# A change to a kernel

A Trainium2 kernel in raw Bass. Each change is traced through the code before it is run; then its result is given, and at the end why.

## The inputs

From the reference program:

~~~python
kernel_name = 'mk_decoder_preln_d1_seqx_r8_4acd30'
~~~

The reference program's inputs, by name, type and shape:

~~~text
x: float32 [32, 56, 256]
ctx_2048: float32 [32, 1500, 256]
mask_BxS2_ik0: int32 [32, 1500]
L0_attn_gamma: float32 [256]
L0_attn_Wq: float32 [256, 2048]
L0_attn_Wkv: float32 [256, 256]
L0_attn_Wo: float32 [2048, 256]
L0_xattn_Wq: float32 [256, 256]
L0_xattn_bq: float32 [256]
L0_xattn_Wk: float32 [256, 256]
L0_xattn_bk: float32 [256]
L0_xattn_Wv: float32 [256, 256]
L0_xattn_bv: float32 [256]
L0_xattn_Wo: float32 [256, 256]
L0_xattn_bo: float32 [256]
L0_xattn_ln_gamma: float32 [256]
L0_xattn_ln_beta: float32 [256]
L0_xattn_residual_scale: float32 []
L0_ffn_gate_w: float32 [1024, 256]
L0_ffn_gate_b: float32 [1024]
L0_ffn_val_w: float32 [1024, 256]
L0_ffn_val_b: float32 [1024]
L0_ffn_out_w: float32 [256, 1024]
L0_ffn_out_b: float32 [256]
~~~

## The kernel

This version passes the check below. Parts that the changes do not touch are left out, as marked.

~~~python
from contextlib import ExitStack
import numpy as np
import concourse.bass as bass
from concourse import mybir
from concourse.alu_op_type import AluOpType as ALU
F32 = mybir.dt.float32
F32R = mybir.dt.float32r
BF16 = mybir.dt.bfloat16
I32 = mybir.dt.int32
ACT = mybir.ActivationFunctionType
X = mybir.AxisListType.X
P = 128
BATCH, S, D = 32, 56, 256
T_CTX = 1500
DC = D // P
ROWS = 2 * S
PAIRS = BATCH // 2
AH, DH = 16, 128
XH, HD = 16, 16
HG, HJ = 4, 4
HR, HE = 4, 2
HID = 4 * D
EPS = 1e-5
GROUP = 4
GROUPS = BATCH // GROUP
GP = GROUP // 2
GR = GROUP * S
AU = AH // 2
SP = 64
RING = 3
TOTALS = (4, 8, 12)
N_EARLY = 8
N_LATE = 6
WEIGHTS_AT = 13
TILE = 125
CHUNK = 500
CT = CHUNK // TILE
BC = T_CTX // CHUNK
BT = T_CTX // TILE
PC = 2 * BC
PT = 2 * BT
# ... lines 42 to 49 stand in the diff
VW = 2 * HD
ROUND = 12582912.0
LIMIT_LO, LIMIT_HI = float(np.exp(-50.0)), float(np.exp(50.0))
def wait_apart(eng, sem, value, open_sem):
    if not isinstance(value, int):
        value = eng.to_reg(value)
    eng.wait_ge(open_sem, 1)
    eng.wait_ge(sem, value)
class Chain:
    def __init__(self, eng, sem, base=0):
        self.eng, self.sem, self.base, self.n = eng, sem, base, 0
    def inc(self, ins):
        self.n += 1
        ins.then_inc(self.sem, 1)
    def value(self):
        return self.base + self.n
    def wait(self):
        self.eng.wait_ge(self.sem, self.value())
    def __call__(self, ins):
        self.inc(ins)
        self.wait()
def block_a(nc, dram, keep, early):
    rows, queries, gate_q, val_q, out_q, w_scale = keep
    w_raw = early.raw
    ctx = ExitStack()
    with ctx:
        def sb(name, shape, dt=F32):
            return ctx.enter_context(nc.sbuf_tensor(name, shape, dt))
        def sem(name):
            return ctx.enter_context(nc.semaphore(name))
        w_q = sb("w_q", [P, DC, AH * DH])
        early.share(w_q[:, :, :].rearrange("p c n -> p (c n)"))
        w_kv = sb("w_kv", [P, DC, 2 * DH])
        w_oh = sb("w_oh", [P, AH, D], F32R)
        w_ol = sb("w_ol", [P, AH, D], F32R)
        w_xq = sb("w_xq", [P, DC, D])
        b_xq = sb("b_xq", [P, DC])
        gamma = sb("gamma", [P, DC])
        cos = sb("cos", [P, S])
        sin = sb("sin", [P, S])
        causal = sb("causal", [P, S])
        ident = sb("ident_a", [P, P])
        ones = sb("ones_a", [P, P])
        w_sum = sb("w_sum", [P, 3])
        w_inv = sb("w_inv", [P, 3])
        stats = sb("stats", [ROWS, PAIRS, 6])
        moments = sb("moments", [ROWS, PAIRS, 2])
# ... lines 97 to 175 left out
        half = AU // 2
        units = [("norm", 0), ("kv", 0)] + [("q", 0, u) for u in range(half)] + [("norm", 1)]
        units += [("q", 0, u) for u in range(half, AU)] + [("kv", 1)]
        for p in range(PAIRS):
            g, j = divmod(p, GP)
# ... lines 181 to 187 left out
            if p in TOTALS:
                units += [("total", TOTALS.index(p))]
# ... lines 190 to 220 left out
        def _(sp):
# ... lines 222 to 232 left out
            for first, last, raw in O_PARTS:
                sp.dma_start(raw.rearrange("p (h n) -> p h n", n=D),
                             dram["attn_Wo"].rearrange("(h p) n -> p h n", p=P)[:, first:last, :]).then_inc(wo_in, 16)
# ... lines 236 to 259 left out
        def _(pool):
# ... lines 261 to 301 left out
            for u in range(AU):
                sines(("q", 0, u))
                if u == half - 1:
                    power1(2)
            sines(("kv", 1))
            for p in range(PAIRS):
                g, j = divmod(p, GP)
# ... lines 309 to 329 left out
        def _(dve):
            chain = Chain(dve, step_a)
            def norm_stats(first, last):
                for p in range(first, last):
                    chain.inc(nc.vector.bn_stats(stats[:, p, :], rows[:, p, :]))
                chain.wait()
                for p in range(first, last):
                    chain.inc(nc.vector.bn_aggr(moments[:, p, :], stats[:, p, :]))
                chain.wait()
                nc.vector.tensor_scalar(var_eps[:, first:last], moments[:, first:last, 1], 1.0 + EPS, EPS * EPS,
# ... lines 340 to 413 left out
            def quantise(n, part):
# ... lines 415 to 418 left out
                elif part == 1:
# ... lines 420 to 426 left out
                elif part == 2:
# ... lines 428 to 440 left out
            for u in range(1, half):
# ... lines 442 to 445 left out
            for u in range(half, AU):
# ... lines 447 to 450 left out
            for p in range(PAIRS):
                g, j = divmod(p, GP)
# ... lines 453 to 489 left out
        def _(act):
# ... lines 491 to 512 left out
            def exps(p):
# ... lines 514 to 550 left out
            for u in range(AU):
                if u == half:
# ... lines 553 to 556 left out
            for p in range(PAIRS):
                g, j = divmod(p, GP)
# ... lines 559 to 563 left out
                exps(p)
                if p == PAIRS - 1:
                    early.split_high(nc, act, early_w_in, early_w_high, early_ctx_in[0], early_high)
# ... lines 567 to 590 left out
        def _(pe):
# ... lines 592 to 628 left out
            def scores(p):
                g, j = divmod(p, GP)
                wait_rotated(pe, ROT[("kv", g)])
                if p:
                    pe.wait_ge(scores_read, p)
                for u in range(AU):
                    wait_rotated(pe, ROT[("q", g, u)])
                    for b in range(2):
                        for h in range(2):
                            ins = nc.tensor.matmul(score_ps[SP * h:SP * h + SP, b, u * S:(u + 1) * S],
                                                   qT[g % 2][:, u, 2 * j + b, h, :], keyT[g % 2][:, 2 * j + b, :],
                                                   start=True, stop=True, skip_group_check=True)
                ins.then_inc(scores_done, 1)
# ... lines 642 to 650 left out
            def out_heads(p, k):
                g, j = divmod(p, GP)
# ... lines 653 to 661 left out
            def out_rows(p):
# ... lines 663 to 665 left out
                if p < PLAIN:
                    for first, last, raw in O_PARTS:
                        for h in range(first, last):
                            ins = nc.tensor.matmul(to[0:ROWS, 0:D], out_plain(h // AU)[:, h % AU, :],
                                                   raw[:, D * (h - first):D * (h - first + 1)], start=(h == 0),
# ... lines 671 to 711 left out
            for u in range(AU):
                if u == half:
# ... lines 714 to 718 left out
            for p in range(PAIRS):
                g, j = divmod(p, GP)
                more = [AU // 2 * j + k for k in range(AU // 2)] if g + 1 < GROUPS else []
                scores(p)
# ... lines 723 to 730 left out
                if p in TOTALS:
                    total(TOTALS.index(p))
# ... lines 733 to 771 left out
class Early:
    def __init__(self, sb):
# ... lines 774 to 782 left out
        self.top = sb("top", [TILE, BATCH, BT])
# ... lines 784 to 788 left out
    def share(self, room):
        n = 2 * DC * D
        self.w_f = room[:, 0:n].rearrange("p (k c n) -> p k c n", k=2, c=DC)
        self.mask_i = room[0:TILE, n:n + BATCH * BT].bitcast(I32).rearrange("p (b t) -> p b t", b=BATCH)
# ... lines 793 to 803 left out
    def split_high(self, nc, act, w_in, w_high, ctx_in, high_ready):
        act.wait_ge(w_in, 32)
        for k in range(2):
            nc.scalar.copy(self.w_h[:, k, :, :], self.w_f[:, k, :, :]).then_inc(w_high, 1)
        act.wait_ge(ctx_in, 16)
        for k in range(DC):
            nc.scalar.copy(self.high[:, k, :], self.ring(0)[:, k, :]).then_inc(high_ready, 1)
    def split_low(self, nc, pool, high_ready):
        for k in range(DC):
            pool.wait_ge(high_ready, k + 1)
            nc.gpsimd.tensor_tensor(self.low[:, k, :], self.ring(0)[:, k, :], self.high[:, k, :].bitcast(F32), ALU.subtract)
    def spread_queries(self, nc, pool, queries):
        for n in range(2):
            for k in range(DC):
                nc.gpsimd.tensor_tensor(
                    self.spread[n][:, k, :, :],
                    queries[:, k, n * S:(n + 1) * S].unsqueeze(1).to_broadcast([P, HE, S]),
                    self.head_of[:, :].unsqueeze(2).to_broadcast([P, HE, S]), ALU.mult)
    def set_up(self, nc, dve, chain, w_high, loaded):
        dve.wait_ge(w_high, 2)
        for k in range(2):
            nc.vector.tensor_tensor(self.w_l[:, k, :, :], self.w_f[:, k, :, :],
                                    self.w_h[:, k, :, :].bitcast(F32), ALU.subtract)
        dve.wait_ge(loaded, 16 * N_EARLY)
        chain(nc.vector.tensor_scalar(self.top[:, :, :], self.mask_i, 0.5, LIMIT_HI, ALU.is_gt, ALU.mult))
        chain.inc(nc.vector.tensor_scalar(self.top[:, :, :], self.top[:, :, :], LIMIT_LO, None, ALU.add))
        chain(nc.vector.tensor_scalar(self.res[:, :], self.res[:, :], 0.0, 0.3, ALU.max, ALU.min))
        chain.inc(nc.vector.tensor_scalar(self.b_xo[:, :], self.b_xo[:, :], self.res[:, 0:1], None, ALU.mult))
def block_b(nc, dram, out, keep, early):
    rows, queries, gate_q, val_q, out_q, w_scale = keep
    ctx = ExitStack()
    with ctx:
        def sb(name, shape, dt=F32):
            return ctx.enter_context(nc.sbuf_tensor(name, shape, dt))
        def sem(name):
            return ctx.enter_context(nc.semaphore(name))
        raw = [early.ring(0), early.ring(1), sb("raw2", [P, DC, CHUNK])]
        high = [early.high, sb("high1", [P, DC, CHUNK], F32R)]
        low = [early.low, sb("low1", [P, DC, CHUNK], F32R)]
        w_h, w_l, b_k, spread, top = early.w_h, early.w_l, early.b_k, early.spread, early.top
        head_of, ident_h, b_v, b_xo, res, part = early.head_of, early.ident_h, early.b_v, early.b_xo, early.res, early.part
        w_xo = sb("w_xo", [P, HG // 2, D])
        ln_gamma = sb("ln_gamma", [ROWS, D])
        ln_beta = sb("ln_beta", [ROWS, D])
        gate_b = sb("gate_b", [ROWS, HID])
        val_b = sb("val_b", [ROWS, HID])
# ... lines 850 to 856 stand in the diff
        delta = sb("delta", [ROWS, D])
        x3 = sb("x3", [ROWS, D])
        x3_bias = sb("x3_bias", [ROWS, D])
        z3 = sb("z3", [ROWS, D])
        stats = sb("stats_b", [ROWS, 6])
        moments = sb("moments_b", [ROWS, 2])
        var_eps = sb("var_eps_b", [ROWS, 1])
        rstd = sb("rstd_b", [ROWS, 1])
        minus_half = sb("minus_half_b", [ROWS, 1])
        amax = sb("amax", [ROWS, 2])
        spread3 = sb("spread3", [ROWS, 1])
        quant = sb("quant", [ROWS, 2])
        dequant = sb("dequant", [ROWS, 3])
        xq = sb("xq", [ROWS, D], BF16)
        xqT = sb("xqT", [P, DC, ROWS], BF16)
        gate = sb("gate", [ROWS, HID])
        sig = sb("sig", [ROWS, HID])
        hidden = sb("hidden", [ROWS, HID])
        hq = sb("hq", [ROWS, HID], BF16)
        hqT = sb("hqT", [P, HID // P, ROWS], BF16)
        y_out = sb("y_out", [ROWS, D])
        score_ps = ctx.enter_context(nc.psum_tensor("score_ps", [P, HR, 512], F32))
        proj_ps = [ctx.enter_context(nc.psum_tensor(f"proj_ps{n}", [P, 512], F32)) for n in range(2)]
        sum_ps = ctx.enter_context(nc.psum_tensor("sum_ps", [P, HG, S], F32))
        side_ps = ctx.enter_context(nc.psum_tensor("side_ps", [P, 512], F32))
        ctx_in = [sem(f"ctx_in{n}") for n in range(3)]
        late_in = sem("late_in")
        setup_p = sem("setup_p")
        high_ready = sem("high_ready")
        low_ready = sem("low_ready")
        piece_ready = sem("piece_ready")
        keys_ready = sem("keys_ready")
        vals_ready = sem("vals_ready")
        spread_ready = sem("spread_ready")
        scores_ready = sem("scores_ready")
        exps_ready = sem("exps_ready")
        probs_ready = sem("probs_ready")
        probs_used = sem("probs_used")
        sums_read = sem("sums_read")
        tail_step = sem("tail_step")
        div_step = sem("div_step")
        side_ready = sem("side_ready")
        side_read = sem("side_read")
        heads_ready = sem("heads_ready")
        var_ready = sem("var_ready_b")
        rstd_ready = sem("rstd_ready_b")
# ... lines 903 to 911 left out
        LAST = PAIRS - 1
# ... lines 913 to 917 left out
        def up_ps(p, n):
            return score_ps[0:ROWS, n - 2, :] if p == LAST else side_ps[0:ROWS, :]
        block = ctx.enter_context(nc.Block())
        @block.sync
        def _(sp):
# ... lines 923 to 937 left out
            def body(i, first, last):
                for c in range(PC):
                    if last and c >= 3:
                        break
                    if PC * i + c:
                        sp.wait_ge(low_ready, DC * (PC * i + c))
                    load(c % 3, 2 * i + 1 + c // BC, c)
                if not first:
                    store(i - 1)
            body(0, True, False)
            for i in range(1, LAST):
                body(i, False, False)
            body(LAST, False, True)
            store(LAST)
            sp.wait_ge(out_stored, 16 * PAIRS)
        @block.gpsimd
        def _(pool):
# ... lines 955 to 968 left out
                        queries[:, k, n * S:(n + 1) * S].unsqueeze(1).to_broadcast([P, HE, S]),
                        head_of[:, :].unsqueeze(2).to_broadcast([P, HE, S]), ALU.mult).then_inc(spread_ready, 1)
            def add_beta(p):
                if p == 0:
                    pool.wait_ge(late_in, 16 * N_LATE)
                nc.gpsimd.tensor_tensor(rows[:, p, :], rows[:, p, :], ln_beta[:, :], ALU.add).then_inc(rows_ready, 1)
            def add_bias(p):
                pool.wait_ge(x3_ready, p + 1)
                nc.gpsimd.tensor_tensor(x3_bias[:, :], x3[:, :], out_b[:, :], ALU.add).then_inc(bias_ready, 1)
            def power(n):
                pool.wait_ge(var_ready, n + 1)
                nc.gpsimd.tensor_tensor(rstd[:, :], var_eps[:, :], minus_half[:, :], ALU.pow).then_inc(rstd_ready, 1)
            def body(i, first, last):
                for c in range(PC):
                    if not (last and c >= PC - 2):
                        pool.wait_ge(piece_ready, 4 * (PC * i + c + 1))
                        split_low(PC * i + c + 2, (c + 2) % 3, 2 * i + (c + 2) // 3 + 1, c % 2)
                    if c == 0 and not first:
                        pool.wait_ge(scores_ready, NT * i)
                        spread_queries(2 * i + 1, 1)
                    if c == 1 and not first:
                        power(2 * (i - 1))
                        power(2 * (i - 1) + 1)
                        add_bias(i - 1)
                    if c == 3:
                        add_beta(i)
                    if c == 3 and not last:
                        pool.wait_ge(scores_ready, NT * i + BN)
                        spread_queries(2 * i + 2, 0)
            split_low(1, 1, 1, 1)
            body(0, True, False)
            for i in range(1, LAST):
                body(i, False, False)
            body(LAST, False, True)
            power(2 * LAST)
            power(2 * LAST + 1)
            add_bias(LAST)
        @block.scalar
        def _(act):
            def split_high(ring, load_n, r, k):
                wait_chunk(act, ring, load_n)
                nc.scalar.copy(high[r][:, k, :], raw[ring][:, k, :]).then_inc(high_ready, 1)
            def keys_out(x, p, r):
                act.wait_ge(piece_ready, 4 * x + p + 1)
                nc.scalar.activation(keys[r][:, p, :], proj_ps[p][:, 0:CHUNK], ACT.Identity,
                                     bias=b_k[:, p:p + 1]).then_inc(keys_ready, 1)
# ... lines 1015 to 1022 stand in the diff
                act.wait_ge(gate_ready, 2 * p + k + 1)
# ... lines 1024 to 1041 stand in the diff
                keys_out(0, p, 0)
            body(0, True, False)
            for i in range(1, LAST):
                body(i, False, False)
            body(LAST, False, True)
            for k in range(2):
                gate_tanh(LAST, k)
        @block.vector
        def _(dve):
            def values_copy(x, q, r):
                dve.wait_ge(piece_ready, 4 * x + q + 3)
                nc.vector.tensor_copy(vals[r][:, 2 * q:2 * q + 2, :, 0:HD],
                                      proj_ps[q][0:TILE, :].rearrange("p (k h d) -> p k h d", k=2, d=HD))\
# ... lines 1055 to 1061 stand in the diff
            def read_sums(i, k):
                even, odd = sum_ps[:, 0::2, :], sum_ps[:, 1::2, :]
                chain = Chain(dve, div_step, DIVS * (2 * i + k))
                dve.wait_ge(probs_used, NT * i + BN * (k + 1))
                chain.inc(nc.vector.tensor_scalar(totals[:, k, :, :], odd, part[:, 0:1], None, ALU.mult))
                chain(nc.vector.tensor_scalar(sums[:, k, :, :], odd, part[:, 1:2], None, ALU.mult))
                chain.inc(nc.vector.scalar_tensor_tensor(totals[:, k, :, :], even, part[:, 1:2], totals[:, k, :, :],
                                                         ALU.mult, ALU.add))
                chain(nc.vector.scalar_tensor_tensor(sums[:, k, :, :], even, part[:, 0:1], sums[:, k, :, :],
                                                     ALU.mult, ALU.add))
                nc.vector.sem_inc(sums_read, 1)
                assert chain.n == READS
            def divide(p, k):
                chain = Chain(dve, div_step, DIVS * (2 * p + k) + READS)
                chain(nc.vector.stream_shuffle(totals[:, k, :, :].rearrange("p a s -> p (a s)"),
                                               totals[:, k, :, :].rearrange("p a s -> p (a s)"), SWAP))
                chain(nc.vector.reciprocal(totals[:, k, :, :], totals[:, k, :, :]))
                chain(nc.vector.tensor_tensor(sums[:, k, :, :], sums[:, k, :, :], totals[:, k, :, :], ALU.mult))
                assert READS + chain.n == DIVS
                nc.vector.tensor_tensor(heads[:, :, k, :], sums[:, k, :, :],
                                        b_v[:, :].unsqueeze(2).to_broadcast([P, HG // 2, S]), ALU.add)\
                  .then_inc(heads_ready, 1)
            def side(p, n):
                dve.wait_ge(side_ready, SIDES * p + n + 1)
            def tail_steps(p, first):
                chain = Chain(dve, tail_step, TAIL * p)
                def moments_of(src):
                    chain.inc(nc.vector.bn_stats(stats[:, :], src))
                    chain.wait()
                    chain(nc.vector.bn_aggr(moments[:, :], stats[:, :]))
                    nc.vector.tensor_scalar(var_eps[:, :], moments[:, 1:2], EPS, None, ALU.add).then_inc(var_ready, 1)
                def project():
                    side(p, 0)
                    nc.vector.scalar_tensor_tensor(delta[:, :], side_ps[0:ROWS, 0:D], res[:, 0:1], b_xo[:, :],
                                                   ALU.mult, ALU.add).then_inc(side_read, 1)
                    dve.wait_ge(side_read, SIDES * p + 1)
                    moments_of(delta[:, :])
                def add_delta():
                    chain(nc.vector.scalar_tensor_tensor(delta[:, :], delta[:, :], moments[:, 0:1], ln_gamma[:, :],
                                                         ALU.subtract, ALU.mult))
                    dve.wait_ge(rstd_ready, 2 * p + 1)
                    dve.wait_ge(rows_ready, p + 1)
                    nc.vector.scalar_tensor_tensor(x3[:, :], delta[:, :], rstd[:, 0:1], rows[:, p, :],
                                                   ALU.mult, ALU.add).then_inc(x3_ready, 1)
                    dve.wait_ge(x3_ready, p + 1)
                    moments_of(x3[:, :])
                    chain(nc.vector.tensor_scalar(z3[:, :], x3[:, :], moments[:, 0:1], None, ALU.subtract))
# ... lines 1109 to 1122 left out
                def quantise_hidden():
                    chain(nc.vector.tensor_reduce(amax[:, 1:2], hidden[:, :], X, ALU.max, apply_absolute_value=True))
                    chain(nc.vector.tensor_scalar(amax[:, 1:2], amax[:, 1:2], 1e-5, 1.0 / 127.0, ALU.max, ALU.mult))
                    chain(nc.vector.reciprocal(quant[:, 1:2], amax[:, 1:2]))
                    quantise(1, hidden[:, :], hq[:, :])
                    chain.inc(nc.vector.tensor_scalar(dequant[:, 2:3], amax[:, 1:2], w_scale[0:ROWS, 2:3], None, ALU.mult))
                def rows_turned():
                    side(p, 1)
                    nc.vector.tensor_copy(xqT[:, :, :].rearrange("p c n -> p (c n)"),
                                          side_ps[:, 0:ROWS].bitcast(BF16)).then_inc(side_read, 1)
                def gates(k):
                    side(p, 2 + k)
                    chain.wait()
                    nc.vector.scalar_tensor_tensor(gate[:, 512 * k:512 * k + 512], up_ps(p, 2 + k), dequant[:, 0:1],
                                                   gate_b[:, 512 * k:512 * k + 512], ALU.mult, ALU.add)\
                      .then_inc(gate_ready, 1)
                    dve.wait_ge(gate_ready, 2 * p + k + 1)
                    nc.vector.sem_inc(side_read, 1)
                def values_(k):
                    side(p, 4 + k)
                    chain.inc(nc.vector.scalar_tensor_tensor(
                        hidden[:, 512 * k:512 * k + 512], up_ps(p, 4 + k), dequant[:, 1:2],
                        val_b[:, 512 * k:512 * k + 512], ALU.mult, ALU.add))
                    chain.wait()
                    nc.vector.sem_inc(side_read, 1)
                def silu(k):
                    h = slice(512 * k, 512 * k + 512)
                    dve.wait_ge(sig_ready, 2 * p + k + 1)
                    chain(nc.vector.scalar_tensor_tensor(sig[:, h], sig[:, h], 1.0, gate[:, h], ALU.add, ALU.mult))
                    chain(nc.vector.scalar_tensor_tensor(hidden[:, h], sig[:, h], 0.5, hidden[:, h], ALU.mult, ALU.mult))
                def hidden_turned():
                    side(p, 6)
                    nc.vector.tensor_copy(hqT[:, :, :].rearrange("p c n -> p (c n)"),
                                          side_ps[:, 0:HID // P * ROWS // 2].bitcast(BF16)).then_inc(side_read, 1)
                def finish():
                    side(p, 7)
                    chain.wait()
                    if not first:
                        dve.wait_ge(out_stored, 16 * p)
                    dve.wait_ge(bias_ready, p + 1)
                    nc.vector.scalar_tensor_tensor(y_out[:, :], side_ps[0:ROWS, 0:D], dequant[:, 2:3], x3_bias[:, :],
                                                   ALU.mult, ALU.add).then_inc(out_ready, 1)
                    dve.wait_ge(out_ready, p + 1)
                    nc.vector.sem_inc(side_read, 1)
                    assert chain.n == TAIL
                return {0: lambda: divide(p, 0), 1: lambda: divide(p, 1), 2: project, 3: add_delta, 4: quantise_rows,
# ... lines 1169 to 1198 stand in the diff
                values_copy(0, q, 0)
            body(0, True, False)
            dve.wait_ge(late_in, 16 * N_LATE)
# ... lines 1202 to 1209 stand in the diff
                    step()
        @block.tensor
        def _(pe):
            def piece(x, p, r, cold=False):
                if p == 0 and x:
                    pe.wait_ge(low_ready, DC * x)
                if p >= 2:
                    pe.wait_ge(keys_ready, 2 * x + p - 1)
                elif not cold:
                    pe.wait_ge(vals_ready, 2 * x + p - 1)
                if p < 2:
                    terms = [(w_h, high), (w_h, low), (w_l, high)]
                    for n, (w, part) in enumerate(terms):
                        for k in range(DC):
                            ins = nc.tensor.matmul(proj_ps[p][:, 0:CHUNK], w[:, 0, k, p * P:(p + 1) * P],
                                                   part[r][:, k, :], start=(n == 0 and k == 0),
                                                   stop=(n == 2 and k == DC - 1))
                else:
                    terms = [(high, w_h), (high, w_l), (low, w_h)]
                    for q in range(2):
                        at = (2 * (p - 2) + q) * TILE
                        for n, (part, w) in enumerate(terms):
                            for k in range(DC):
                                ins = nc.tensor.matmul(proj_ps[p - 2][0:TILE, q * D:(q + 1) * D],
                                                       part[r][:, k, at:at + TILE], w[:, 1, k, :],
                                                       start=(n == 0 and k == 0), stop=(n == 2 and k == DC - 1))
                ins.then_inc(piece_ready, 1)
            def scores(i, t, warm):
                c, at = t // 2, 2 * (t % 2)
                if t % 2 == 0:
                    pe.wait_ge(keys_ready, 2 * (PC * i + c) + 2)
                if t % BN == 0 and i:
                    pe.wait_ge(spread_ready, DC * (2 * i + t // BN - 1))
                if warm:
                    pe.wait_ge(exps_ready, NT * i + t)
                for half in range(2):
                    for k in range(DC):
                        for r in range(HR):
                            to = half * QW + k * HE * S
                            ins = nc.tensor.matmul(
                                score_ps[0:TILE, r, to:to + HE * S],
                                keys[c % 2][32 * r:32 * r + 32, k, (at + half) * TILE:(at + half + 1) * TILE],
                                spread[t // BN][32 * r:32 * r + 32, k, :, :].rearrange("p e s -> p (e s)"),
                                start=True, stop=True)
                ins.then_inc(scores_ready, 1)
            def value_and_ones(r, tile, head):
                at = (tile * XH + head) * VW - (HD if head // HJ % 2 else 0)
                return vals[r][:, :, :, :].rearrange("p t h v -> p (t h v)")[:, at:at + VW]
            def add_up(i, t, warm):
                c, at = t // 2, 2 * (t % 2)
                b = t // BN
                pe.wait_ge(vals_ready, 2 * (PC * i + c) + t % 2 + 1)
                if t % BN == 0 and warm:
                    pe.wait_ge(sums_read, 2 * i + b)
                for half in range(2):
                    pe.wait_ge(probs_ready, 2 * (NT * i + t) + half + 1)
                    for g in range(HG):
                        for h in range(HJ):
                            k, r, e = (HJ * g + h) // (HR * HE), (HJ * g + h) // HE % HR, h % HE
# ... lines 1269 to 1275 stand in the diff
            def side(p, n, ready, value):
                if n:
                    pe.wait_ge(side_read, SIDES * p + n)
                pe.wait_ge(ready, value)
            def tail_steps(p):
                def project():
                    side(p, 0, heads_ready, 2 * p + 2)
                    for a in range(HG // 2):
                        ins = nc.tensor.matmul(side_ps[0:ROWS, 0:D], heads[:, a, :, :].rearrange("p k s -> p (k s)"),
                                               w_xo[:, a, :], start=(a == 0), stop=(a == HG // 2 - 1))
                    ins.then_inc(side_ready, 1)
                def turn_rows():
                    side(p, 1, xq_ready, p + 1)
                    for c in range(DC):
                        ins = nc.tensor.transpose(side_ps[:, c * ROWS // 2:(c + 1) * ROWS // 2].bitcast(BF16),
                                                  xq[:, c * P:(c + 1) * P], ident_h[0:ROWS, 0:ROWS])
                    ins.then_inc(side_ready, 1)
                def up(n, w, k):
                    if p == LAST:
                        pe.wait_ge(exps_ready, NT * PAIRS)
                        pe.wait_ge(side_read, SIDES * p + 2)
                    else:
                        side(p, n, side_read, SIDES * p + 2)
                    for c in range(DC):
                        ins = nc.tensor.matmul(up_ps(p, n), xqT[:, c, :], w[:, c, 512 * k:512 * k + 512],
                                               start=(c == 0), stop=(c == DC - 1))
                    ins.then_inc(side_ready, 1)
                def turn_hidden():
                    side(p, 6, hq_ready, p + 1)
                    for c in range(HID // P):
                        ins = nc.tensor.transpose(side_ps[:, c * ROWS // 2:(c + 1) * ROWS // 2].bitcast(BF16),
                                                  hq[:, c * P:(c + 1) * P], ident_h[0:ROWS, 0:ROWS])
                    ins.then_inc(side_ready, 1)
                def down():
                    side(p, 7, side_read, SIDES * p + 7)
                    for c in range(HID // P):
                        ins = nc.tensor.matmul(side_ps[0:ROWS, 0:D], hqT[:, c, :], out_q[:, c, :],
                                               start=(c == 0), stop=(c == HID // P - 1))
                    ins.then_inc(side_ready, 1)
                return {2: project, 5: turn_rows, 6: lambda: up(2, gate_q, 0), 7: lambda: up(3, gate_q, 1),
                        8: lambda: up(4, val_q, 0), 9: lambda: up(5, val_q, 1), 11: turn_hidden, 12: down}
            def spare(n):
# ... lines 1318 to 1342 stand in the diff
            body(0, True, False)
            pe.wait_ge(late_in, 16 * N_LATE)
            for i in range(1, LAST):
                body(i, False, False)
            body(LAST, False, True)
            spare(6)
            add_up(LAST, NT - 1, True)
            steps = tail_steps(LAST)
            spare(14)
            steps[2]()
            spare(22)
            steps[5]()
            spare(1)
            for t in range(6, 10):
                steps[t]()
            spare(33)
            steps[11]()
            spare(3)
            steps[12]()
def build(nc, dram, out):
    ctx = ExitStack()
    with ctx:
        def sb(name, shape, dt=F32):
            return ctx.enter_context(nc.sbuf_tensor(name, shape, dt))
        keep = (sb("rows", [ROWS, PAIRS, D]), sb("queries", [P, DC, BATCH * S]), sb("gate_q", [P, DC, HID], BF16),
                sb("val_q", [P, DC, HID], BF16), sb("out_q", [P, HID // P, D], BF16), sb("w_scale", [P, 3]))
        early = Early(sb)
        block_a(nc, dram, keep, early)
        block_b(nc, dram, out, keep, early)
def constants():
    inv_freq = (1.0 / np.float32(10000.0) ** (np.arange(0, DH, 2, dtype=np.float32) / np.float32(DH))).astype(np.float32)
    angle = np.arange(S, dtype=np.float32)[:, None] * inv_freq[None, :]
    cos, sin = np.cos(angle).astype(np.float32).T, np.sin(angle).astype(np.float32).T
    row = np.arange(P)
    pos = np.arange(P) % SP
    return {
        "c_ident": np.eye(P, dtype=np.float32),
        "c_ident_h": np.eye(P, dtype=mybir.dt.np(BF16)),
        "c_cos": np.concatenate([cos, cos], 0),
        "c_sin": np.concatenate([-sin, sin], 0),
        "c_causal": np.where(np.arange(S)[None, :] > pos[:, None], np.float32(-3e38), np.float32(0)).astype(np.float32),
        "c_part": np.stack([row % (2 * HD) < HD, row % (2 * HD) >= HD], 1).astype(np.float32),
        "c_head_of": (row[:, None] // HD % HE == np.arange(HE)[None, :]).astype(np.float32),
    }
def kernel(x, ctx_2048, mask_BxS2_ik0, L0_attn_gamma, L0_attn_Wq, L0_attn_Wkv, L0_attn_Wo, L0_xattn_Wq, L0_xattn_bq,
           L0_xattn_Wk, L0_xattn_bk, L0_xattn_Wv, L0_xattn_bv, L0_xattn_Wo, L0_xattn_bo, L0_xattn_ln_gamma,
           L0_xattn_ln_beta, L0_xattn_residual_scale, L0_ffn_gate_w, L0_ffn_gate_b, L0_ffn_val_w, L0_ffn_val_b,
# ... lines 1390 to 1393 left out
    arrays = {
        "x": a(x).reshape(BATCH * S, D),
        "ctxT": a(ctx_2048).transpose(0, 2, 1),
        "mask": a(mask_BxS2_ik0).reshape(BATCH, BT, TILE).transpose(2, 0, 1),
# ... lines 1398 to 1415 left out
~~~

## The check

Each version is built for the chip and then run in the instruction-level simulator with its race detector on. The run must end, and the outputs must be finite and agree with the reference within bounds. A version can fail by a data race, a semaphore race, a deadlock, NaN or inf, wrong values, a read of memory that it has not written, or a refusal by the build. The simulator fills memory that was never written with NaN and refuses most reads of bytes that still belong to an earlier tile. The race detector takes semaphore waits and drains, with what follows from them, as order. Queue order serves between TensorE's matmuls and transposes, except in the row-tile case below; on another engine it does not order a compute instruction's write after an earlier compute instruction's read, whatever the distance. It also counts as data races, when nothing orders them, two engines on one PSUM bank and 32-partition quadrant, reads included; two matmuls from different row tiles of one tiling mode into one bank and quadrant; and two Pool instructions in which different Q7 cores both read or both write the same 16 partitions, the cores being counted from each operand's start partition. A wait on an engine's compute instruction covers its earlier compute instructions. Most reads of SBUF or PSUM bytes last written under another tensor's name are refused, padding included.

## Change 1, to the kernel above

~~~diff
--- before.py
+++ after.py
@@ -42,8 +42,8 @@
 QW = DC * HE * S
 NT = PT // 2
 BN = BT // 2
-GATES = (7, 8)
-AFTER = (2, 5)
+TWINS = NT // 2
+SLOTS = 3
 SWAP = [(n + HD) % (2 * HD) for n in range(2 * HD)]
 READS = 4
 DIVS = 7
@@ -850,7 +850,7 @@
         out_b = sb("out_b", [ROWS, D])
         keys = [sb(f"keys{n}", [P, DC, CHUNK]) for n in range(2)]
         vals = [sb(f"vals{n}", [TILE, CT, XH, VW]) for n in range(2)]
-        exps = [sb(f"exps{n}", [TILE, 2, HR, QW]) for n in range(2)]
+        exps = [sb(f"exps{n}", [TILE, 2, HR, QW]) for n in range(SLOTS)]
         sums = sb("sums_b", [P, 2, HG // 2, S])
         totals = sb("totals", [P, 2, HG // 2, S])
         heads = sb("heads", [P, HG // 2, 2, S])
@@ -1015,8 +1015,8 @@
             def exp_twin(i, t, warm):
                 act.wait_ge(scores_ready, NT * i + t + 1)
                 if warm:
-                    act.wait_ge(probs_used, NT * i + t - 1)
-                nc.scalar.activation(exps[t % 2][:, :, :, :].rearrange("p h r n -> p r h n"),
+                    act.wait_ge(probs_used, NT * i + t - SLOTS + 1)
+                nc.scalar.activation(exps[t % SLOTS][:, :, :, :].rearrange("p h r n -> p r h n"),
                                      score_ps[0:TILE, :, 0:2 * QW].rearrange("p r (h n) -> p r h n", h=2),
                                      ACT.Exp, scale=0.25).then_inc(exps_ready, 1)
             def gate_tanh(p, k):
@@ -1024,18 +1024,19 @@
                 nc.scalar.activation(sig[:, 512 * k:512 * k + 512], gate[:, 512 * k:512 * k + 512], ACT.Tanh,
                                      scale=0.5).then_inc(sig_ready, 1)
             def body(i, first, last):
-                for t in range(NT):
-                    c, half = divmod(t, 2)
-                    x = PC * i + c
-                    exp_twin(i, t, not first or t >= 2)
-                    if half == 0:
-                        for p in range(DC):
-                            if not (last and c == PC - 1):
-                                keys_out(x + 1, p, (c + 1) % 2)
-                            if not (last and c >= PC - 2):
-                                split_high((c + 2) % 3, 2 * i + (c + 2) // 3 + 1, c % 2, p)
-                    if not first and t in GATES:
-                        gate_tanh(i - 1, GATES.index(t))
+                for m in range(TWINS):
+                    x = PC * i + m
+                    exp_twin(i, 2 * m, not first or 2 * m >= SLOTS)
+                    if not first and m == 4:
+                        gate_tanh(i - 1, 1)
+                    exp_twin(i, 2 * m + 1, not first or 2 * m + 1 >= SLOTS)
+                    for p in range(DC):
+                        if not (last and m == PC - 1):
+                            keys_out(x + 1, p, (m + 1) % 2)
+                        if not (last and m >= PC - 2):
+                            split_high((m + 2) % 3, 2 * i + (m + 2) // 3 + 1, m % 2, p)
+                    if not first and m == 3:
+                        gate_tanh(i - 1, 0)
             for k in range(DC):
                 split_high(1, 1, 1, k)
             for p in range(2):
@@ -1055,7 +1056,7 @@
                   .then_inc(vals_ready, 1)
             def limit(i, t, half):
                 dve.wait_ge(exps_ready, NT * i + t + 1)
-                tile = exps[t % 2][:, half, :, :].rearrange("p r n -> p (r n)")
+                tile = exps[t % SLOTS][:, half, :, :].rearrange("p r n -> p (r n)")
                 n, at = 2 * i + t // BN, 2 * (t % BN) + half
                 nc.vector.tensor_scalar(tile, tile, LIMIT_LO, top[:, n, at:at + 1], ALU.max, ALU.min)\
                   .then_inc(probs_ready, 1)
@@ -1169,30 +1170,30 @@
                         5: rows_turned, 6: lambda: gates(0), 7: lambda: gates(1), 8: lambda: (values_(0), silu(0)),
                         9: lambda: (values_(1), silu(1)), 10: quantise_hidden,
                         11: hidden_turned, 12: finish}
+            AHEAD = (0, 10)
             TAIL = 2 + 1 + 2 + 2 + 3 + 1 + 2 + 2 + 4 + 3 + 1 + 1
             def body(i, first, last):
                 tail = {} if first else tail_steps(i - 1, False)
-                for t in range(NT):
-                    c, half = divmod(t, 2)
+                for m in range(TWINS):
+                    e, o = 2 * m, 2 * m + 1
+                    if e in AHEAD and e in tail:
+                        tail[e]()
                     for k in range(2):
-                        if t:
-                            limit(i, t - 1, k)
-                        elif not first:
-                            limit(i - 1, NT - 1, k)
-                    if t == 1 and not first:
+                        limit(i, e, k)
+                    if e == 0 and not first:
                         read_sums(i - 1, 1)
-                    if t == BN + 1:
+                    if e == BN:
                         read_sums(i, 0)
-                    if t in tail and t not in AFTER:
-                        tail[t]()
-                    if last and t == BN + 3:
+                    if e in tail and e not in AHEAD:
+                        tail[e]()
+                    for k in range(2):
+                        limit(i, o, k)
+                    if o in tail:
+                        tail[o]()
+                    if last and o == BN + 3:
                         divide(i, 0)
-                    for q in range(2) if half == 1 and not (last and c == PC - 1) else ():
-                        if q == 1 and t in tail and t in AFTER:
-                            tail[t]()
-                        values_copy(PC * i + c + 1, q, (c + 1) % 2)
-                    if half == 0 and t in tail and t in AFTER:
-                        tail[t]()
+                    for q in range(2) if not (last and m == PC - 1) else ():
+                        values_copy(PC * i + m + 1, q, (m + 1) % 2)
                 if not first:
                     tail[NT]()
             for q in range(2):
@@ -1202,8 +1203,6 @@
             for i in range(1, LAST):
                 body(i, False, False)
             body(LAST, False, True)
-            for half in range(2):
-                limit(LAST, NT - 1, half)
             read_sums(LAST, 1)
             for t, step in tail_steps(LAST, False).items():
                 if t:
@@ -1269,7 +1268,7 @@
                             col = (k * HE + e) * S
                             ins = nc.tensor.matmul(
                                 sum_ps[32 * h:32 * h + VW, g, :], value_and_ones(c % 2, at + half, HJ * g + h),
-                                exps[t % 2][:, half, r, col:col + S],
+                                exps[t % SLOTS][:, half, r, col:col + S],
                                 start=(t % BN == 0 and half == 0 and g == 0),
                                 stop=(t % BN == BN - 1 and half == 1), skip_group_check=True)
                 ins.then_inc(probs_used, 1)
@@ -1318,25 +1317,35 @@
                 keep_clock(nc, early.idle, proj_ps[0][:, :], n)
             def body(i, first, last):
                 tail = {} if first else tail_steps(i - 1)
-                for t in range(NT):
-                    c, half = divmod(t, 2)
-                    scores(i, t, not first or t >= 1)
-                    if t in tail and t not in AFTER:
-                        tail[t]()
-                    if not (last and c == PC - 1):
-                        for p in (2 * half, 2 * half + 1):
-                            piece(PC * i + c + 1, p, (c + 1) % 2)
-                    if t in tail and t in AFTER:
-                        tail[t]()
-                    if last and c == PC - 1:
+                for m in range(TWINS):
+                    e, o = 2 * m, 2 * m + 1
+                    x, r = PC * i + m + 1, (m + 1) % 2
+                    scores(i, e, not first or e >= 1)
+                    for n in (e - 2, e - 1):
+                        if n >= 0:
+                            add_up(i, n, not first or n >= BN)
+                        elif not first:
+                            add_up(i - 1, NT + n, True)
+                    if first and m == 0:
+                        piece(x, 0, r)
+                        piece(x, 1, r)
+                    scores(i, o, True)
+                    if e in tail:
+                        tail[e]()
+                    if not (first and m == 0) and not (last and m == PC - 1):
+                        piece(x, 0, r)
+                        piece(x, 1, r)
+                    if o in tail:
+                        tail[o]()
+                    if not (last and m == PC - 1):
+                        piece(x, 2, r)
+                        piece(x, 3, r)
+                    else:
                         pe.wait_ge(vals_ready, 2 * PC * PAIRS)
                         spare(3)
-                    if t == NT - 1 and not first:
+                        add_up(i, e, True)
+                    if o == NT - 1 and not first:
                         tail[NT]()
-                    if t:
-                        add_up(i, t - 1, not first or t - 1 >= BN)
-                    elif not first:
-                        add_up(i - 1, NT - 1, True)
             for p in range(4):
                 piece(0, p, 0, cold=True)
             pe.wait_ge(setup_p, 3)
~~~

### Trace

1. Hunks in order.
- Constants: `GATES`, `AFTER` go; `TWINS = NT // 2` and `SLOTS = 3` arrive. With BT=12, PT=24: NT=12, BN=6, PC=6, TWINS=6.
- `exps` gets three slots.
- `exp_twin`: slot `t % SLOTS`, wait on `probs_used`.
- ACT `body`: two exps, then `keys_out`/`split_high`; tanh calls moved.
- `limit`: slot index.
- DVE `body`: limits in the same trip as their exps, `AHEAD = (0, 10)`, `read_sums` and `values_copy` moved; the final limits after the loop are removed.
- `add_up`: slot index.
- PE `body`: `add_up` delayed to the next pair, pieces moved; the last trip has a separate `add_up(i, e, True)`.

2. Space. One slot is 2·4·224·4 = 7168 bytes. Block_b's listed tensors come to about 96 KB and `keep` to about 43 KB. Early is partly unseen, so no exact total exists; growth is small.

3. Is a slot overwritten before its use ends? 12 is a multiple of 3, so slots line up across batches pairs. Exp t replaces t-3, whose `add_up` brings `probs_used` to NT·i+t-2, which is `NT * i + t - SLOTS + 1`. First body: t=0,1,2 cold, t=3 waits for 1. For i=1, t=0 it waits for 10, namely add_up(0,9). That add_up waited for both limits, so the DVE rewrite is covered too. All three users index `t % SLOTS`.

4. Are the counts of `probs_ready` right? DVE now limits 0,1 | 2,3 | ... | 10,11 in each body, two increments each, so `2 * (NT * i + t) + half + 1` names the same half. Limit 11 is inside the body, hence the removed trailing lines lose nothing.

5. Does each `add_up` happen once and in order? For i=0: m=0 none; m=1 does 0,1; m=5 does 8,9. For i=1, m=0, n=-2,-1 gives add_up(0,10), (0,11). Body LAST: m=5 does 8,9, then `add_up(i, e, True)` does 10; `add_up(LAST, NT - 1, True)` does 11. Complete.

6. PE/ACT cycle? Middle trip m=2: PE scores(4) waits for exp 3; add_up(2), (3) wait for limits of DVE trip 1; scores(5) waits for exp 4. Exp 4 needs add_up(1), issued in trip 1. Exp 5 needs add_up(2), issued before scores(5). In trip 0 of a later body, exp 1 needs add_up(i-1,10), issued right after scores(i,0), whose limit ended in the previous body. No cycle.

7. `sum_ps`. add_up(i,0) at PE m=1 waits `sums_read` ≥ 2i, given by `read_sums(i - 1, 1)` at DVE m=0. That needs `probs_used` NT·i, reached by PE m=0 without any wait on it. `read_sums(i, 0)` at e=6 needs add_up(5), issued at PE m=3 after scores(6), before scores(7); add_up(6) at m=4 waits for 2i+1. The bank is never read and written together.

8. `div_step` order: read_sums(i,0), divide(i,0) ahead of limit at the next m=0, then read_sums(i,1), divide(i,1) at o=1. This matches bases DIVS·(2i+k) and +READS. LAST: divide at o=9, read_sums(LAST,1) after the body, step 0 skipped by `if t:`. Could read_sums(i,0) rewrite `sums` under the earlier heads operation? DVE passed `side(p, 0)`, whose PE work waited for `heads_ready`; ordered.

9. `vals`. values_copy(6i+m+1) overwrites the buffer of chunk m-1, read by add_up 2m-2 and 2m-1. The copy waits for piece 2 or 3, issued after both add_ups. MATMULs complete in program order according to the Trainium skill's TensorE page, so that wait covers them. At m=0 the readers are add_up(i-1,10),(11), also earlier. The added LAST add_up(10) reads chunk 5, whose copies ended at m=4; nothing writes over it.

10. `keys`, `high`, `proj_ps`. keys_out of chunk m+1 replaces chunk m-1, last read by scores 2m-1; ACT has already waited for scores 2m+1. split_high into `m % 2` comes after keys_out, whose piece wait covers all pieces of chunk m. Piece 2 waits `keys_ready` 2x+1, piece 0 waits `vals_ready` 2x-1, so the projection banks stay guarded. Cold start: pieces (1,0),(1,1) precede scores(0,1), neither depending on the other. In LAST m=5 `vals_ready` 192 equals 96 chunks times 2, reached at DVE m=4; spare's `proj_ps[0]` is then free. keep_clock's body is not printed.

11. Tail steps and deadlock. The DVE order stays 0..12, PE order 2,5,6,7,8,9,11,12.
- m=1: PE project needs heads from DVE m=0. DVE add_delta waits on Pool power, which sits behind split_low of chunk 3 and so behind ACT split_high at m=1; that needs PE pieces 0,1 of m=1, after PE tail[2]. None needs add_delta. Closed.
- m=2: turn_rows waits for quantise_rows, which follows only limit(4). Pieces 2,3 wait behind it harmlessly.
- m=3: PE tail[6], pieces 0,1, tail[7] waiting for gates(0). ACT tanh 0 comes after keys_out, while piece 2 waits for keys_out rather than tanh. gates(1) comes after limit(7), whose exp 7 is before the tanh.
- m=4: ACT tanh 1 before exp 9 needs gates(1) of DVE m=3, whose PE step is in m=3. silu(0) needs tanh 0, queued before exp 8. PE values steps do not wait for silu. silu(1) after limit(9) finds tanh 1 done.
- m=5: quantise_hidden precedes limit(10) and needs only silu(1); turn_hidden then has `hq_ready`. hidden_turned is before the copies, down after piece 3, finish last. finish needs store(i-2), issued at the end of SP's earlier body.

12. `score_ps`: exp t-1 is awaited before every scores t, and `scores(i, o, True)` holds also for t=1. The row tiles keep their own banks r. For LAST the up steps wait `exps_ready` NT·PAIRS. Pool's spread waits count scores 6 and 12, which no reordering changed; spread for BN is ready from c=0, for the next body from c=3 after pieces of chunk 3, issued at m=2.

13. Tail reuse on DVE: `sig` and `gate` of the previous pair are ended by chain waits before new gates; `TAIL` and `DIVS` counts are unchanged, so the assertions hold. The new neighbours of quantise_hidden are values_copy and limit, which touch other tensors.

14. Weighing: no fault survives. The riskiest new access is add_up moved after the next scores against the `vals` rewrite and the third slot. The PE order before piece 2 and `act.wait_ge(probs_used, NT * i + t - SLOTS + 1)` close them. What remains is unseen helper code and the tight web of waits; a pass is expected.

Verdict before the run: it passes the check (chance of passing: 88 in 100).

### Result

The version passed the check. It also gave the right result on a Trainium2 chip.

## Why change 1 passed

A near version deadlocked:

~~~text
DeadlockException: Deadlock detected!
simulate(): machine quiescent with 7 timeline(s) still parked — deadlock:
  Core 0: DVE waits for an instruction of its own.
  Core 0: DVE is stuck at I-7332 (TensorScalarPtr, kernel.py:1069): div_step (Sem174) is 6 and must be >= 9. DVE I-7332 (TensorScalarPtr, kernel.py:1069) would add 1, but DVE is stuck at it; 217 more instructions would add to it.
  Core 0: PE is stuck at I-11231 (EventSemaphore, just before kernel.py:1269): sums_read (Sem172) is 1 and must be >= 2. DVE I-7335 (EventSemaphore, just before kernel.py:1077) would add 1, but comes 2 instructions after I-7332, where DVE is stuck; 30 more instructions would add to it.
[cut]
~~~

From that version to this one:

~~~diff
--- before.py
+++ after.py
@@ -1171,5 +1171,5 @@
                         9: lambda: (values_(1), silu(1)), 10: quantise_hidden,
                         11: hidden_turned, 12: finish}
-            HIDDEN = 10
+            AHEAD = (0, 10)
             TAIL = 2 + 1 + 2 + 2 + 3 + 1 + 2 + 2 + 4 + 3 + 1 + 1
             def body(i, first, last):
@@ -1177,5 +1177,5 @@
                 for m in range(TWINS):
                     e, o = 2 * m, 2 * m + 1
-                    if e == HIDDEN and e in tail:
+                    if e in AHEAD and e in tail:
                         tail[e]()
                     for k in range(2):
@@ -1185,5 +1185,5 @@
                     if e == BN:
                         read_sums(i, 0)
-                    if e in tail and e != HIDDEN:
+                    if e in tail and e not in AHEAD:
                         tail[e]()
                     for k in range(2):
~~~

The easiest place to break was the order of the `div_step` increments. `read_sums` and `divide` wait for absolute values: `read_sums(i, k)` starts from `DIVS * (2 * i + k)`, and `divide` adds `READS` to that base. With `READS = 4` and `DIVS = 7`, `divide(0, 0)` must raise the semaphore from 4 to 7 before `read_sums(0, 1)` runs.

In body 1 the passing version does this. `AHEAD = (0, 10)` with `if e in AHEAD and e in tail:` puts `divide(p, 0)` at the top of trip 0, before `read_sums(i - 1, 1)`.

The near version moved only step 10 ahead. Step 0 ran after `read_sums`. There `read_sums(0, 0)` had given 4, and the first two instructions of `read_sums(0, 1)` made it 6. The next wait asked for 7 + 2 = 9. The missing 3 belonged to `divide(0, 0)`, later on the same engine. This fits "div_step (Sem174) is 6 and must be >= 9" and "DVE waits for an instruction of its own". PE then waited in `add_up(1, 0)` for `sums_read` 2, which DVE gives only after that point.

The other moves hold too: 12 is a multiple of 3, and each `exp_twin` wait covers the `add_up` that last read its slot. The deciding rule comes from the code's own counts.

The trace in hindsight. Step 8 decided it: it set out read_sums(i,0), divide(i,0), read_sums(i,1), divide(i,1) and matched them to the bases. Step 14 ranked the `vals` rewrite and the third slot as riskiest, while the near run shows the `div_step` order was the fragile one.

Step 11 is false in "needs only silu(1)": `quantise_hidden` reduces all of `hidden[:, :]`, so it also needs `silu(0)`, which runs earlier at m=4. The conclusion stands.

Steps 2, 10, 11 and 13 rested partly on left-out lines: Early's size, `keep_clock`, `store` and `quantise_rows` (for `TAIL`). The result settles that the build had space and the run ended with right values. The chip result was reported separately.

To carry over. When steps that share a semaphore with absolute wait values are reordered on one engine, write down the running count at each wait in the first trip that has all of them, and check that every earlier share of the base is issued before it.
